# A change to a kernel

A Trainium2 kernel in raw Bass. Each change is traced through the code before it is run; then its result is given, and at the end why.

## The inputs

The reference program's inputs, by name, type and shape:

~~~text
x: float32 [16, 128, 128]
ctx_1024: float32 [16, 128, 128]
fside_Bx16xSxS2_0: float32 [16, 16, 128, 128]
L0_xattn_Wq: float32 [128, 128]
L0_xattn_bq: float32 [128]
L0_xattn_Wk: float32 [128, 128]
L0_xattn_bk: float32 [128]
L0_xattn_Wv: float32 [128, 128]
L0_xattn_bv: float32 [128]
L0_xattn_Wo: float32 [128, 128]
L0_xattn_bo: float32 [128]
L0_ffn_ln1_g: float32 [128]
L0_ffn_ln1_b: float32 [128]
L0_ffn_ln2_g: float32 [128]
L0_ffn_ln2_b: float32 [128]
L0_ffn_wq: float32 [128, 128]
L0_ffn_bq: float32 [128]
L0_ffn_wk: float32 [128, 128]
L0_ffn_bk: float32 [128]
L0_ffn_wv: float32 [128, 128]
L0_ffn_bv: float32 [128]
L0_ffn_wo: float32 [128, 128]
L0_ffn_bo: float32 [128]
L0_ffn_gate_w: float32 [128, 8]
L0_ffn_gate_b: float32 [8]
L0_ffn_w1: float32 [8, 128, 512]
L0_ffn_b1: float32 [8, 512]
L0_ffn_w2: float32 [8, 512, 128]
L0_ffn_b2: float32 [8, 128]
~~~

## The kernel

This version passes the check below. Parts that the changes do not touch are left out, as marked.

~~~python
import numpy as np
from contextlib import ExitStack
import concourse.bass as bass
from concourse import mybir
B, S, D = 16, 128, 128
NH, HD = 16, 8
E, F = 8, 512
FC = F // 128
EPS = 1e-5
SCALE = HD ** -0.5
G = 4
NG = NH // G
PAIR = 2 * S
VS = 16
MASKED = -1e30
NB = 3 * B
NP = NB // 2
FIRST_CROSS, FIRST_FFN = B, 2 * B
CROSS_PAIR, FFN_PAIR = B // 2, B
NRING, NBIAS, NVAUG, NBIASED = 4, 5, 8, 3
TILE = 128
NTILES = B * S // TILE + E - 1
TBUF = 4
WIDTH = 2 * D + 1
SELF, CROSS, FFN = 0, 1, 2
FIRST_STEP, LAST_STEP = 0, 1
BIAS_AT = {4: 16, 6: 17, 8: 18, 10: 19, 12: 20}
LAST_NORMS = {42: 0, 43: 1, 44: 2, 45: 3, 46: 4, 47: 5, 49: 6, 51: 7}
LAST_SLOT = 52
def layer(b):
    return b // B
def player(q):
    return 2 * q // B
def projected_first(b):
    c = b - 4 if b <= 35 else b - 3
    return c if FIRST_CROSS <= c < NB else None
def projected_second(b):
    return 32 if b == 35 else None
def pair_turns():
    turns = []
    for b in range(NB):
        if FIRST_CROSS <= b + 2 < NB:
            turns += [("max", b + 2, 0), ("max", b + 2, 1)]
        turns += [("exp", b, 0), ("exp", b, 1)]
    return {turn: n % 3 for n, turn in enumerate(turns)}
PAIR_BANKS = pair_turns()
def wait(eng, sem, value):
    if value > 0:
        eng.wait_ge(sem, value)
def build(nc, a, out):
    f32, bf16, i32 = mybir.dt.float32, mybir.dt.bfloat16, mybir.dt.int32
    ALU, ACT, AX = mybir.AluOpType, mybir.ActivationFunctionType, mybir.AxisListType
    ctx = ExitStack()
    with ctx:
        def sb(name, shape, dt=f32):
            return ctx.enter_context(nc.sbuf_tensor(name, shape, dt))
        def sem(name):
            return ctx.enter_context(nc.semaphore(name))
        def bank(name):
            return ctx.enter_context(nc.psum_tensor(name, [128, 512], f32))
# ... lines 61 to 71 left out
        kT = sb("kT", [128, NRING, PAIR])
        q_lane = sb("q_lane", [128, NRING, G, PAIR])
# ... lines 74 to 90 left out
        identb = sb("identb", [128, 128], bf16)
        causal = sb("causal", [128, G, S], bf16)
        pick = sb("pick", [128, G, S], bf16)
        zero = sb("zero", [128, 1])
# ... lines 95 to 112 left out
        before = sb("before", [128, 128])
# ... lines 114 to 134 left out
        pair_banks = ctx.enter_context(nc.psum_tensor("pair_banks", [128, 6, 512], f32))
# ... lines 136 to 140 left out
        att_scratch = nc.dram_tensor("att_scratch", (2, NH, S, HD), f32, kind="Internal").ap()
        routed = nc.dram_tensor("routed_rows", (NTILES * TILE, WIDTH), f32, kind="Internal").ap()
# ... lines 143 to 146 left out
        s_bias = [sem(f"bias_loaded{i}") for i in range(NBIAS)]
        s_lane = sem("lane_masks")
        s_pool_const = sem("pool_constants")
        s_ident = sem("identity_causal_zeros")
        s_dve_const = sem("dve_constants")
        s_wq = sem("wq_scaled")
        s_stats = sem("stats_ready")
        s_mv = sem("meanvar_ready")
        s_ve = sem("vareps_ready")
        s_rstd = sem("rstd_ready")
        s_shift = sem("norm_shift_ready")
        s_y = sem("ffn_input_ready")
        s_xn = sem("xn_ready")
        s_t = sem("transposed")
        s_hT = sem("hT_ready")
        s_qkp = sem("qk_products")
        s_selfT = sem("self_transposed_taken")
        s_qkT = sem("qk_taken")
        s_qlane = sem("queries_masked")
        s_klane = sem("keys_masked")
        s_resbias = sem("residual_biased")
        s_vp = sem("v_products")
        s_vself = sem("self_v_ready")
        s_v = sem("v_ready")
        s_mp = sem("max_products")
        s_mfree = sem("max_bank_read")
        s_rmax = sem("row_maxes")
        s_sub = sem("maxes_subtracted")
        s_mhi = sem("max_high_part")
        s_mparts = sem("max_parts")
        s_mtr = sem("max_transposed")
        s_maxT = sem("maxT_ready")
        s_e = sem("scores_ready")
        s_p = sem("probs_ready")
        s_pv = sem("outputs_added")
        s_out = sem("out_copied")
        s_otr = sem("out_transposed")
        s_inv = sem("rowsum_inverted")
        s_att = sem("attention_ready")
        s_attw = [sem(f"attention_written{i}") for i in range(2)]
        s_attr = [sem(f"attention_rows_loaded{i}") for i in range(2)]
        s_atr = sem("attention_transposed")
        s_attT = sem("attT_ready")
        s_oproj = sem("out_projected")
        s_res = sem("residual_done")
        s_g = sem("gate_products")
        s_logits = sem("logits_ready")
        s_hn2 = sem("hn2T_ready")
        s_rr = sem("rows_summed")
        s_chain = sem("gate_chain")
        s_onehot = sem("choices_ready")
        s_rank = sem("rank_products")
        s_route = sem("positions_ready")
        s_fill = sem("filler_written")
        s_routed = sem("rows_routed")
        s_values = [sem(f"values_loaded{i}") for i in range(TBUF)]
        s_residuals = [sem(f"residuals_loaded{i}") for i in range(TBUF)]
        s_stored = [sem(f"tile_stored{i}") for i in range(TBUF)]
        s_xT = sem("tile_transposed")
        s_tT = sem("hn2T_tile_ready")
        s_up = sem("hidden_products")
        s_w1 = sem("tile_w1_copied")
        s_midA = sem("first_half_rectified")
        s_midD = sem("second_half_rectified")
        s_dn = sem("expert_output")
        s_moe_out = sem("moe_ready")
        s_sum = sem("tile_summed")
        WEIGHTS = 15 * 16
        MOE_LOADS = (2 * E + 2) * 16
        block = ctx.enter_context(nc.Block())
        def tile_range(s, ahead):
            return 0 <= s + ahead < NTILES
        def norm_pair(q):
            return q - NP if q >= NP else None
        def prep_bank(q):
            return small if q == 1 else work
        def pair(kind, b, half):
            p = PAIR_BANKS[kind, b, half]
            return pair_banks[:, 2 * p:2 * p + 2, :]
        def bank_of(kind, b, g):
            return pair_banks[:, 2 * PAIR_BANKS[kind, b, g // 2] + g % 2, :]
        def pair_done(eng, q):
            if q < 0:
                return
            if player(q) == CROSS:
                eng.wait_ge(s_mp, 4 * (q - CROSS_PAIR) + 4)
            else:
                eng.wait_ge(s_e, 4 * q + 4)
        @block.sync
        def _(sp):
            xr = a["x"].rearrange("b s d -> s b d")
            def load_ctx(q):
                i, n = q % 2, 2 * q - B
                if q - 2 >= CROSS_PAIR:
                    sp.wait_ge(s_t, q - 1)
                sp.dma_start(ctx_in[:, i, :, :], a["ctx"][n:n + 2].rearrange("b s d -> s b d")).then_inc(s_ctx[i], 16)
            def load_expert(b):
                e = (b - FIRST_FFN - 1) // 2
                if b == FIRST_FFN + 1:
                    sp.wait_ge(s_mfree, 2 * B)
                if b % 2 == 1:
                    sp.dma_start(w1[:, e, :], a["w1"][e]).then_inc(s_moe, 16)
                else:
                    sp.dma_start(w2[:, e, :, :], a["w2"][e].rearrange("(c p) h -> p c h", p=128)).then_inc(s_moe, 16)
            def write_attention(c):
                sp.wait_ge(s_att, c + 1)
                if c - 2 >= FIRST_CROSS:
                    sp.wait_ge(s_attr[c % 2], 16 * ((c - 2 - B) // 2 + 1))
                sp.dma_start(att_scratch[c % 2].rearrange("h t d -> t h d"),
                             att[:, c % 2, :].rearrange("p (h d) -> p h d", d=HD)).then_inc(s_attw[c % 2], 16)
            def read_attention(c):
                sp.wait_ge(s_attw[c % 2], 16 * ((c - B) // 2 + 1))
                if c - 2 >= FIRST_CROSS:
                    sp.wait_ge(s_atr, c - 2 - B + 1)
                sp.dma_start(att_rows[:, c % 2, :],
                             att_scratch[c % 2].rearrange("h (a r) d -> (h a) (r d)", a=HD)).then_inc(s_attr[c % 2], 16)
            def write_filler(t):
                tiles = slice(t * 8, min(t * 8 + 8, NTILES))
                n = tiles.stop - tiles.start
                sp.wait_ge(s_pool_const, 8)
                sp.dma_start(routed.rearrange("(t p) w -> p t w", p=TILE)[:, tiles, :],
                             filler[:].unsqueeze(1).to_broadcast([128, n, WIDTH])).then_inc(s_fill, 16)
            weights = [(wx[k][:], a["w_" + k]) for k in wx]
            weights.append((cols[:], a["cols"]))
            weights += [(rows[:, i, :], a[k].partition_broadcast(128)) for i, k in enumerate(("xbv", "xbo", "fbv", "fbo"))]
            weights += [(gate_w[:, 0:E], a["gate_w"]), (gate_b[:], a["gate_b"].partition_broadcast(128))]
            def load_weights(first, last):
                for dst, src in weights[first:last]:
                    sp.dma_start(dst, src).then_inc(s_w, 16)
# ... lines 276 to 294 left out
            def load_values(i):
                wait(sp, s_xT, i + 1 - TBUF)
                sp.dma_start(tile_xn[:, i % TBUF, :],
                             routed[i * TILE:(i + 1) * TILE, 0:D]).then_inc(s_values[i % TBUF], 16)
            def load_residuals(i):
                wait(sp, s_stored[i % TBUF], i // TBUF * 16)
                sp.dma_start(tile_res[:, i % TBUF, :],
                             routed[i * TILE:(i + 1) * TILE, D:WIDTH]).then_inc(s_residuals[i % TBUF], 16)
# ... lines 303 to 310 left out
        def _(pool):
# ... lines 312 to 329 left out
            def mask_lanes(dst, src):
                return nc.gpsimd.tensor_tensor(dst, src.unsqueeze(1).to_broadcast([128, G, PAIR]),
                                               in_lane[:].unsqueeze(2).to_broadcast([128, G, PAIR]), ALU.mult)
            def self_queries(q):
                i = q % NRING
                pool.wait_ge(s_selfT, q + 1)
                pair_done(pool, q - NRING)
                mask_lanes(q_lane[:, i, :, :], kT[:, i, :]).then_inc(s_qlane, 1)
            def masked_keys(q):
                i = q % NRING
                pool.wait_ge(s_qkT, q - CROSS_PAIR + 1)
                pair_done(pool, q - NRING)
                mask_lanes(k_lane[:, i, :, :], kT[:, i, :]).then_inc(s_klane, 1)
            def masked_queries(q):
                i = q % NRING
                mask_lanes(q_lane[:, i, :, :], qT[:, i, :]).then_inc(s_qlane, 1)
            def subtract_maxes(b, half):
                i, u, two = b % NBIASED, 2 * (b - B) + half, slice(2 * half, 2 * half + 2)
                pool.wait_ge(s_rmax, u + 1)
                v = biased[:, i, two, :].rearrange("p g (h k) -> p (g h) k", k=S)
                nc.gpsimd.tensor_tensor(v, v, rowmax[:, b % 2, 8 * half:8 * half + 8].unsqueeze(2).to_broadcast([128, 8, S]),
                                        ALU.subtract).then_inc(s_sub, 1)
            def max_parts(b):
                i, n = b % 2, b - FIRST_FFN
                pool.wait_ge(s_mfree, 2 * (b - B) + 2)
                wait(pool, s_mtr, n)
                peak = rowmax[:, i, :].rearrange("p (g h) -> p g h", g=NG)
                parts = maxparts[:].rearrange("p (g c) -> p g c", g=NG)
                nc.gpsimd.tensor_copy(parts[:, :, 0:G], peak).then_inc(s_mhi, 1)
                pool.wait_ge(s_mhi, n + 1)
                nc.gpsimd.tensor_tensor(parts[:, :, G:2 * G], peak, parts[:, :, 0:G],
                                        ALU.subtract).then_inc(s_mparts, 1)
            def self_values(q):
                pool.wait_ge(s_xn, q + 1)
                wait(pool, s_pv, 2 * q - 6)
                for s in range(2):
                    last = nc.gpsimd.tensor_copy(vaug[:, (2 * q + s) % NVAUG, :, 0:3:2, 0:HD],
                                                 xn[:, q % 2, s, :].rearrange("p (h i d) -> p h i d", i=2, d=HD))
                last.then_inc(s_vself, 1)
            def cross_residuals(q):
                pool.wait_ge(s_xn, q + 1)
                for n in (2 * q - B, 2 * q - B + 1):
                    last = nc.gpsimd.tensor_tensor(x_sb[:, n, :], x_sb[:, n, :], rows[:, 1, :], ALU.add)
                last.then_inc(s_resbias, 1)
            def ffn_residuals(q):
                pool.wait_ge(s_rstd, q + 1)
                for s in range(2):
                    n = 2 * q - FIRST_FFN + s
                    last = nc.gpsimd.tensor_scalar(y_sb[:, n, :], x_sb[:, n, :], meanvar[:, q % 2, s, 0:1],
                                                   rstd[:, q % 2, 0, s:s + 1], ALU.subtract, ALU.mult)
                last.then_inc(s_y, 1)
                pool.wait_ge(s_y, q - FFN_PAIR + 1)
                for s in range(2):
                    n = 2 * q - FIRST_FFN + s
                    last = nc.gpsimd.tensor_tensor(y_sb[:, n, :], y_sb[:, n, :], rows[:, 3, :], ALU.add)
                last.then_inc(s_resbias, 1)
            def rows_sum(j):
                two = slice(2 * j, 2 * j + 2)
                nc.gpsimd.tensor_tensor(rows_out[:, two, D:2 * D], x_sb[:, two, :], y_sb[:, two, :],
                                        ALU.add).then_inc(s_rr, 1)
            nc.gpsimd.memset(ident[:], 0.0).then_inc(s_ident, 1)
            nc.gpsimd.memset(minus_half[:], -0.5).then_inc(s_ident, 1)
            nc.gpsimd.memset(causal[:], 0.0).then_inc(s_ident, 1)
            pool.wait_ge(s_ident, 3)
            nc.gpsimd.affine_select(out=ident[:], in_=ident[:], compare_op=ALU.not_equal, fill=1.0, base=0,
                                    pattern=[[-1, 128]], channel_multiplier=1).then_inc(s_ident, 1)
            nc.gpsimd.memset(in_head[:], 1.0).then_inc(s_lane, 1)
            pool.wait_ge(s_lane, 1)
            nc.gpsimd.affine_select(out=in_head[:], in_=in_head[:], compare_op=ALU.is_ge, fill=0.0, base=0,
                                    pattern=[[-HD, G], [-G * HD, NG]], channel_multiplier=1).then_inc(s_lane, 1)
            pool.wait_ge(s_lane, 2)
            nc.gpsimd.affine_select(out=in_head[:], in_=in_head[:], compare_op=ALU.is_ge, fill=0.0, base=HD - 1,
                                    pattern=[[HD, G], [G * HD, NG]], channel_multiplier=-1).then_inc(s_lane, 1)
            inverse_deviation(0)
            nc.gpsimd.affine_select(out=causal[:], in_=causal[:], compare_op=ALU.is_ge, fill=MASKED, base=0,
                                    pattern=[[0, G], [1, S]], channel_multiplier=-1).then_inc(s_ident, 1)
            inverse_deviation(1)
            pool.wait_ge(s_lane, 4)
# ... lines 408 to 434 left out
            for b in range(LAST_SLOT):
# ... lines 436 to 447 left out
                if b % 2 == 1 and q + 3 < NP:
                    if player(q + 3) == SELF:
                        self_queries(q + 3)
                    (self_values, cross_residuals, ffn_residuals)[player(q + 3)](q + 3)
                if b % 2 == 1 and q + 4 < NP:
                    inverse_deviation(q + 4)
                if maxes:
# ... lines 455 to 469 left out
            for n in range(B):
                nc.gpsimd.indirect_dma_start(
                    out=routed, out_offset=bass.IndirectOffsetOnAxis(ap=position_i[:, n:n + 1], axis=0),
                    in_=rows_out[:, n, :], in_offset=None).then_inc(s_routed, 16)
            for i in range(NTILES):
                buf = i % TBUF
                pool.wait_ge(s_sum, i + 1)
                nc.gpsimd.indirect_dma_start(
                    out=out.rearrange("b s d -> (b s) d"),
                    out_offset=bass.IndirectOffsetOnAxis(ap=tile_res[:, buf, :].bitcast(i32)[:, D:D + 1], axis=0),
                    in_=tile_res[:, buf, 0:D], in_offset=None,
                    bounds_check=B * S - 1, oob_is_err=False).then_inc(s_stored[buf], 16)
        @block.tensor
        def _(pe):
            def mm(o, lhsT, rhs, start=True, stop=True, **kw):
                return nc.tensor.matmul(o, lhsT, rhs, start=start, stop=stop, **kw)
            def tr(o, src, stop=True):
                return nc.tensor.matmul(o, src, ident[:], start=True, stop=stop, is_transpose=True)
            let_go = {}
            def claim(bank):
                if bank in let_go:
                    pe.wait_ge(*let_go[bank])
            def transposes(q):
                bk = prep_bank(q)
                claim("small" if q == 1 else "work")
                pe.wait_ge(s_xn, q + 1)
                for s in range(2):
# ... lines 497 to 501 left out
                last.then_inc(s_t, 1)
                if player(q) == SELF:
                    let_go["small" if q == 1 else "work"] = s_selfT, q + 1
                else:
                    let_go["work"] = s_hT, q - CROSS_PAIR + 1
            def qk_products(q):
                cross = player(q) == CROSS
                wq, wk = ("xq", "xk") if cross else ("fq", "fk")
                claim("work")
                pe.wait_ge(s_hT, q - CROSS_PAIR + 1)
                pe.wait_ge(s_wq, 2)
                mm(work[:, 0:PAIR], wx[wq][:], hT[:, 0, :])
                mm(work[:, PAIR:2 * PAIR], wx[wk][:], hT[:, 1 if cross else 0, :]).then_inc(s_qkp, 1)
                let_go["work"] = s_qkT, q - CROSS_PAIR + 1
            def v_products(q):
                cross = player(q) == CROSS
                claim("small")
                for s in range(2):
                    last = mm(small[:, s * S:(s + 1) * S], hT[:, 1 if cross else 0, s * S:(s + 1) * S],
                              wx["xv" if cross else "fv"][:])
                last.then_inc(s_vp, 1)
                let_go["small"] = s_v, q - CROSS_PAIR + 1
            def last_transposes(j):
                claim("work")
                pe.wait_ge(s_xn, NP + j + 1)
                for s in range(2):
                    last = tr(work[:, s * S:(s + 1) * S], rows_out[:, 2 * j + s, 0:D])
                last.then_inc(s_t, 1)
                let_go["work"] = s_hn2, j + 1
            def gate(j):
                claim("work")
                pe.wait_ge(s_hn2, j + 1)
                for s in range(2):
                    last = mm(work[:, s * S:(s + 1) * S], hn2T[:, j % 2, s * S:(s + 1) * S], gate_w[:])
                last.then_inc(s_g, 1)
                let_go["work"] = s_logits, j + 1
            def row_products(kind, b, still, moving, start):
                i, s = b // 2 % NRING, b % 2
                done = []
                for g in range(NG):
                    rows_of = slice(G * HD * g, G * HD * (g + 1))
                    done.append(mm(bank_of(kind, b, g).rearrange("p (h k) -> p h k", h=G),
                                   still[rows_of, i, s * S:(s + 1) * S], moving[rows_of, i, :, s * S:(s + 1) * S],
                                   start=start, stop=kind == "max" or layer(b) == SELF, tile_position=(G * HD * g, 0)))
                return done
            def self_scores(b):
                for g in range(NG):
                    if g % 2 == 0:
                        claim(PAIR_BANKS["exp", b, g // 2])
                    mm(bank_of("exp", b, g), identb[:], causal[:].rearrange("p g k -> p (g k)"), stop=False)
                pe.wait_ge(s_qlane, b // 2 + 1)
                done = row_products("exp", b, kT, q_lane, start=False)
                for half in range(2):
                    done[2 * half + 1].then_inc(s_e, 1)
                    let_go[PAIR_BANKS["exp", b, half]] = s_p, 2 * b + half + 1
            def cross_scores(b, half):
                claim(PAIR_BANKS["exp", b, half])
                pe.wait_ge(s_sub, 2 * (b - B) + half + 1)
                for g in (2 * half, 2 * half + 1):
                    for h in range(G):
                        last = tr(bank_of("exp", b, g)[:, h * S:(h + 1) * S],
                                  biased[:, b % NBIASED, g, h * S:(h + 1) * S])
                last.then_inc(s_e, 1)
                let_go[PAIR_BANKS["exp", b, half]] = s_p, 2 * b + half + 1
            def ffn_scores(b):
                for half in range(2):
                    claim(PAIR_BANKS["exp", b, half])
                pe.wait_ge(s_qlane, CROSS_PAIR + b // 2 - FFN_PAIR + 1)
                row_products("exp", b, kT, q_lane, start=True)
            def less_maxes(b):
                pe.wait_ge(s_maxT, b - FIRST_FFN + 1)
                for h in range(G):
                    for g in range(NG):
                        rows_of = slice(G * HD * g, G * HD * (g + 1))
                        last = mm(bank_of("exp", b, g)[:, h * S:(h + 1) * S], pick[rows_of, h, :],
                                  maxT[rows_of, b % 2, :], start=False, stop=h == G - 1, tile_position=(G * HD * g, 0))
                        if h == G - 1 and g % 2 == 1:
                            last.then_inc(s_e, 1)
                for half in range(2):
                    let_go[PAIR_BANKS["exp", b, half]] = s_p, 2 * b + half + 1
            def score_maxes(b):
                for half in range(2):
                    claim(PAIR_BANKS["max", b, half])
                pe.wait_ge(s_klane, b // 2 - CROSS_PAIR + 1)
                done = row_products("max", b, qT, k_lane, start=True)
                for half in range(2):
                    done[2 * half + 1].then_inc(s_mp, 1)
                    let_go[PAIR_BANKS["max", b, half]] = s_mfree, 2 * (b - B) + half + 1
            def max_transposed(b):
                claim("small")
                pe.wait_ge(s_mparts, b - FIRST_FFN + 1)
                nc.tensor.transpose(small[:].bitcast(bf16)[:, 0:128], maxparts[:], identb[:]).then_inc(s_mtr, 1)
                let_go["small"] = s_maxT, b - FIRST_FFN + 1
            def add_outputs(b):
                claim("work")
                pe.wait_ge(s_p, 2 * b + 2)
                if layer(b) == SELF:
                    pe.wait_ge(s_vself, b // 2 + 1)
                else:
                    pe.wait_ge(s_v, b // 2 - CROSS_PAIR + 1)
                for two in range(2):
                    for i in range(2):
                        for j in range(4):
                            v = vaug[:, b % NVAUG, 4 * two + j, :, :].rearrange("p i c -> p (i c)")
                            head = 2 * (4 * two + j) + i
                            last = mm(work[32 * j:32 * (j + 1), two * S:(two + 1) * S], v[:, VS * i:VS * (i + 2)],
                                      probs[:, b % 2, head // G, head % G * S:(head % G + 1) * S],
                                      start=i == 0, stop=i == 1, tile_position=(0, 32 * j))
                last.then_inc(s_pv, 1)
                let_go["work"] = s_out, b + 1
            def out_transposed(b):
                claim("small")
                pe.wait_ge(s_out, b + 1)
                for two in range(2):
                    last = tr(small[:, two * S:(two + 1) * S], outT[:, b % 2, two * S:(two + 1) * S])
                last.then_inc(s_otr, 1)
                let_go["small"] = s_att, b + 1
            def attention_transposed(b):
                claim("small")
                if layer(b) == CROSS:
                    pe.wait_ge(s_attr[b % 2], 16 * ((b - B) // 2 + 1))
                else:
                    pe.wait_ge(s_att, b + 1)
                tr(small[:, 0:S], (att_rows if layer(b) == CROSS else att)[:, b % 2, :]).then_inc(s_atr, 1)
                let_go["small"] = s_attT, b - B + 1
            def out_projected(b):
                claim("small")
                pe.wait_ge(s_attT, b - B + 1)
                last = mm(small[:, 0:D], attT[:], wx["xo" if layer(b) == CROSS else "fo"][:])
                last.then_inc(s_oproj, 1)
                let_go["small"] = s_res, b + 1
            pe.wait_ge(s_ident, 4)
            for q in range(3):
                transposes(q)
            pe.wait_ge(s_ident, 5)
            pe.wait_ge(s_dve_const, 2)
            for b in range(LAST_SLOT):
                q, c = b // 2, projected_first(b)
                values = b % 2 == 0 and CROSS_PAIR <= q + 2 < NP
                if FIRST_CROSS <= b + 2 < NB:
                    score_maxes(b + 2)
                if b < FIRST_CROSS:
                    self_scores(b)
                    if b >= 2:
# ... lines 646 to 659 left out
                else:
# ... lines 661 to 672 left out
                    if b < NB:
                        less_maxes(b)
                if c is not None and b < FIRST_FFN:
                    attention_transposed(c)
                if b % 2 == 1 and CROSS_PAIR <= q + 3 < NP:
                    qk_products(q + 3)
                if b % 2 == 0 and q + 3 < NP:
                    transposes(q + 3)
                if b >= FIRST_FFN and values:
                    attention_transposed(c)
                if c is not None:
                    out_projected(c)
                if projected_second(b) is not None:
                    attention_transposed(projected_second(b))
                    out_projected(projected_second(b))
# ... lines 688 to 695 left out
            def tile_transposed(i):
                pe.wait_ge(s_values[i % TBUF], i // TBUF * 16 + 16)
                wait(pe, s_tT, i - 1)
                tr((work, small)[i % 2][:, 0:S], tile_xn[:, i % TBUF, :]).then_inc(s_xT, 1)
            def hidden(i):
                pe.wait_ge(s_tT, i + 1)
                pe.wait_ge(s_w1, i + 1)
                wait(pe, s_midA, i - 1)
                wait(pe, s_midD, i - 1)
                for c in range(FC):
                    bk = (sbk, mbk)[c // 2][i % 2]
                    last = mm(bk[:, c % 2 * S:(c % 2 + 1) * S], w1_tile[:, i % 2, c * 128:(c + 1) * 128],
                              hn2T_tile[:, i % 2, :])
                last.then_inc(s_up, 1)
            def expert_output(i):
                e = pe.value_load(tile_expert_i[0:1, i:i + 1], min_val=0, max_val=E - 1)
                pe.wait_ge(s_midA, i + 1)
                pe.wait_ge(s_midD, i + 1)
                wait(pe, s_moe_out, i - 1)
                for c in range(FC):
                    last = mm(obk[i % 2][:, 0:D], midT[:, i % 2, c * S:(c + 1) * S],
                              w2[:, bass.ds(e, 1), c, :].rearrange("p o d -> p (o d)"), start=c == 0, stop=c == FC - 1)
                last.then_inc(s_dn, 1)
# ... lines 719 to 730 left out
        def _(act):
            def normalise(q):
                i, j, first = q % 2, norm_pair(q), 2 * q % B
                act.wait_ge(s_shift, q + 1)
                if j is None:
                    wait(act, s_t, q - 1)
                    if q >= 2 and player(q - 2) == SELF:
                        act.wait_ge(s_vself, q - 1)
                kind = 1 if j is None and player(q) == FFN else 0
                for s in range(2):
                    src = (x_sb if j is None else y_sb)[:, first + s, :]
                    dst = xn[:, i, s, :] if j is None else rows_out[:, 2 * j + s, 0:D]
                    last = nc.scalar.activation(dst, src, ACT.Identity, bias=shift[:, i, s:s + 1],
                                                scale=rstd[:, i, kind, s:s + 1])
                last.then_inc(s_xn, 1)
            def take_hT(q):
                act.wait_ge(s_t, q + 1)
                wait(act, s_vp, q - CROSS_PAIR)
                if player(q) == CROSS:
                    nc.scalar.copy(hT[:].rearrange("p a k -> p (a k)"), work[:]).then_inc(s_hT, 1)
                else:
                    nc.scalar.activation(hT[:, 0, :], work[:, 0:PAIR], ACT.Identity,
                                         bias=cols[:, 5:6], scale=cols[:, 4:5]).then_inc(s_hT, 1)
            def take_selfT(q):
                act.wait_ge(s_t, q + 1)
                pair_done(act, q - NRING)
                nc.scalar.copy(kT[:, q % NRING, :], prep_bank(q)[:, 0:PAIR]).then_inc(s_selfT, 1)
            def take_qk(q):
                first = 0 if player(q) == CROSS else 2
                act.wait_ge(s_qkp, q - CROSS_PAIR + 1)
                pair_done(act, q - NRING)
                for side, dst in enumerate((qT, kT)):
                    last = nc.scalar.activation(dst[:, q % NRING, :], work[:, side * PAIR:(side + 1) * PAIR],
                                                ACT.Identity, bias=cols[:, first + side:first + side + 1], scale=1.0)
                last.then_inc(s_qkT, 1)
            def exponentials(b, half):
                act.wait_ge(s_e, 2 * b + half + 1)
                wait(act, s_pv, b - 1)
                nc.scalar.activation(probs[:, b % 2, 2 * half:2 * half + 2, :], pair("exp", b, half), ACT.Exp,
                                     scale=1.0 if layer(b) == CROSS else SCALE).then_inc(s_p, 1)
            def take_out(b):
                act.wait_ge(s_pv, b + 1)
                wait(act, s_otr, b - 1)
                nc.scalar.copy(outT[:, b % 2, :], work[:, 0:2 * S]).then_inc(s_out, 1)
            def take_attT(b):
                act.wait_ge(s_atr, b - B + 1)
                nc.scalar.copy(attT[:], small[:, 0:S]).then_inc(s_attT, 1)
            def take_hn2T(j):
                act.wait_ge(s_t, NP + j + 1)
                nc.scalar.activation(hn2T[:, j % 2, :], work[:, 0:PAIR], ACT.Identity,
                                     bias=cols[:, 7:8], scale=cols[:, 6:7]).then_inc(s_hn2, 1)
            def load_bias(b):
                i = b % NBIAS
                if b - NBIAS >= FIRST_CROSS:
                    act.wait_ge(s_mfree, 2 * (b - NBIAS - B) + 2)
                nc.scalar.dma_start(bias_in[:, i, :, :],
                             a["bias"][b - B].rearrange("h q k -> q h k")).then_inc(s_bias[i], 16)
            normalise(0)
            normalise(1)
            take_selfT(0)
            normalise(2)
            take_selfT(1)
            take_selfT(2)
            for b in range(LAST_SLOT):
                q, c = b // 2, projected_first(b)
                if b % 2 == 0 and q + 3 < NP:
                    normalise(q + 3)
                if b in LAST_NORMS:
                    normalise(NP + LAST_NORMS[b])
                if b < FIRST_FFN:
                    exponentials(b, 0)
                if b in BIAS_AT:
                    load_bias(BIAS_AT[b])
                elif FIRST_CROSS <= b and b + NBIAS < FIRST_FFN:
                    load_bias(b + NBIAS)
                if b < FIRST_FFN:
                    exponentials(b, 1)
                if 0 <= b - 1 < NB:
                    take_out(b - 1)
                later = b % 2 == 0 and FIRST_FFN <= b and q + 2 < NP
                if c is not None and not later:
                    take_attT(c)
                if FIRST_FFN <= b < NB:
                    exponentials(b, 0)
                if b % 2 == 1 and CROSS_PAIR <= q + 3 < NP:
                    take_qk(q + 3)
                if b % 2 == 0 and q + 3 < NP:
                    if player(q + 3) == SELF:
                        take_selfT(q + 3)
                    else:
                        take_hT(q + 3)
                if c is not None and later:
                    take_attT(c)
                if FIRST_FFN <= b < NB:
                    exponentials(b, 1)
                if projected_second(b) is not None:
                    take_attT(projected_second(b))
                if b in LAST_NORMS:
                    take_hn2T(LAST_NORMS[b])
            def take_tile(i):
                act.wait_ge(s_xT, i + 1)
                wait(act, s_up, i - 1)
                nc.scalar.activation(hn2T_tile[:, i % 2, :], (work, small)[i % 2][:, 0:S], ACT.Identity,
                                     bias=cols[:, 7:8], scale=cols[:, 6:7]).then_inc(s_tT, 1)
            def rectify(i):
                e = act.value_load(tile_expert_i[0:1, i:i + 1], min_val=0, max_val=E - 1)
                act.wait_ge(s_up, i + 1)
                wait(act, s_dn, i - 1)
                for c in range(2):
                    last = nc.scalar.activation(midT[:, i % 2, c * S:(c + 1) * S], sbk[i % 2][:, c * S:(c + 1) * S],
                                                ACT.Relu, bias=b1_cols[:, bass.ds(e, 1), c], scale=1.0)
                last.then_inc(s_midA, 1)
            act.wait_ge(s_moe, MOE_LOADS)
            act.wait_ge(s_route, 1)
            take_tile(0)
            take_tile(1)
# ... lines 847 to 851 left out
        def _(dve):
            def norm_stats(q):
                j = norm_pair(q)
                rows_in = x_sb if j is None else y_sb
                first = 2 * q % B
                if q == 0:
                    dve.wait_ge(s_x[0], 16)
                elif q == 1:
                    dve.wait_ge(s_x[1], 16)
                elif q == 3:
                    dve.wait_ge(s_x[2], 16)
                if j is not None or player(q) != SELF:
                    dve.wait_ge(s_res, 2 * q - B + 2)
                wait(dve, s_xn, q - 1)
                wait(dve, s_mv, q)
                if FFN_PAIR <= q - 2 < NP:
                    dve.wait_ge(s_y, q - 2 - FFN_PAIR + 1)
                for s in range(2):
                    last = nc.vector.bn_stats(stats[:, s, :], rows_in[:, first + s, :])
                last.then_inc(s_stats, 1)
                dve.wait_ge(s_stats, q + 1)
                for s in range(2):
                    last = nc.vector.bn_aggr(meanvar[:, q % 2, s, :], stats[:, s, :])
                last.then_inc(s_mv, 1)
            def take_values(q):
                dve.wait_ge(s_vp, q - CROSS_PAIR + 1)
                wait(dve, s_pv, 2 * q - 6)
                row = rows[:, 0 if player(q) == CROSS else 2, :]
                for s in range(2):
                    last = nc.vector.tensor_tensor(vaug[:, (2 * q + s) % NVAUG, :, 0:3:2, 0:HD],
                                                   small[:, s * S:(s + 1) * S].rearrange("p (h i d) -> p h i d", i=2, d=HD),
                                                   row.rearrange("p (h i d) -> p h i d", i=2, d=HD), ALU.add)
                last.then_inc(s_v, 1)
            def row_maxes(b, half, step):
                i, u, two = b % NBIASED, 2 * (b - B) + half, slice(2 * half, 2 * half + 2)
                peak = rowmax[:, b % 2, 8 * half:8 * half + 8]
                banks = pair("max", b, half)
                if layer(b) == CROSS and step == FIRST_STEP:
                    if half == 0:
                        dve.wait_ge(s_bias[b % NBIAS], 16 * ((b - B) // NBIAS + 1))
                    dve.wait_ge(s_mp, u + 1)
                    if b - NBIASED >= FIRST_CROSS:
                        dve.wait_ge(s_e, 2 * (b - NBIASED) + half + 1)
                    nc.vector.tensor_tensor(biased[:, i, two, :], banks,
                                            bias_in[:, b % NBIAS, 8 * half:8 * half + 8, :].rearrange(
                                                "p (g h) k -> p g (h k)", g=2), ALU.add).then_inc(s_mfree, 1)
                elif layer(b) == CROSS:
                    dve.wait_ge(s_mfree, u + 1)
                    if b - 2 >= FIRST_CROSS:
                        dve.wait_ge(s_sub, u - 3)
                    nc.vector.tensor_reduce(peak, biased[:, i, two, :].rearrange("p g (h k) -> p (g h) k", k=S),
                                            AX.X, ALU.max).then_inc(s_rmax, 1)
                elif step == FIRST_STEP:
                    dve.wait_ge(s_mp, u + 1)
                    if b - 2 < FIRST_FFN:
                        dve.wait_ge(s_sub, 2 * (b - 2 - B) + half + 1)
                    else:
                        dve.wait_ge(s_mparts, b - 2 - FIRST_FFN + 1)
                    nc.vector.tensor_reduce(peak, banks.rearrange("p g (h k) -> p (g h) k", k=S),
                                            AX.X, ALU.max).then_inc(s_mfree, 1)
            def take_maxT(b):
                dve.wait_ge(s_mtr, b - FIRST_FFN + 1)
                if b - 2 >= FIRST_FFN:
                    dve.wait_ge(s_e, 2 * (b - 2) + 2)
                nc.vector.tensor_copy(maxT[:, b % 2, :], small[:].bitcast(bf16)[:, 0:128]).then_inc(s_maxT, 1)
            def take_logits(j):
                dve.wait_ge(s_g, j + 1)
                nc.vector.tensor_tensor(logits[:, 2 * j:2 * j + 2, :],
                                        work[:, 0:2 * S].rearrange("p (s e) -> p s e", s=2)[:, :, 0:E],
                                        gate_b[:].unsqueeze(1).to_broadcast([128, 2, E]), ALU.add).then_inc(s_logits, 1)
            def attention(b):
                dve.wait_ge(s_otr, b + 1)
                o = small[:, 0:2 * S].rearrange("p (h c) -> p h c", c=VS)
                nc.vector.reciprocal(rowsum_inv[:], o[:, :, HD]).then_inc(s_inv, 1)
                dve.wait_ge(s_inv, b + 1)
                if layer(b - 2) == CROSS:
                    dve.wait_ge(s_attw[b % 2], 16 * ((b - 2 - B) // 2 + 1))
                elif layer(b - 2) == FFN:
                    dve.wait_ge(s_atr, b - 2 - B + 1)
                nc.vector.tensor_tensor(att[:, b % 2, :].rearrange("p (h d) -> p h d", d=HD), o[:, :, 0:HD],
                                        rowsum_inv[:].unsqueeze(2).to_broadcast([128, NH, HD]),
                                        ALU.mult).then_inc(s_att, 1)
                if layer(b) == SELF:
                    dve.wait_ge(s_att, b + 1)
                    nc.vector.tensor_tensor(x_sb[:, b, :], x_sb[:, b, :], att[:, b % 2, :],
                                            ALU.add).then_inc(s_res, 1)
            def residual(b):
                res = x_sb if layer(b) == CROSS else y_sb
                dve.wait_ge(s_resbias, b // 2 - CROSS_PAIR + 1)
                dve.wait_ge(s_oproj, b - B + 1)
                r = res[:, b % B, :]
                nc.vector.tensor_tensor(r, small[:, 0:D], r, ALU.add).then_inc(s_res, 1)
            nc.vector.memset(vaug[:], 0.0).then_inc(s_chain, 1)
            dve.wait_ge(s_chain, 1)
            for i in (0, 2):
                last = nc.vector.memset(vaug[:, :, :, i, HD:HD + 1], 1.0)
            last.then_inc(s_dve_const, 1)
            norm_stats(0)
            dve.wait_ge(s_lane, 3)
            nc.vector.tensor_reduce(in_lane[:], in_head[:], AX.X, ALU.add).then_inc(s_lane, 1)
            dve.wait_ge(s_ident, 4)
            nc.vector.tensor_copy(identb[:], ident[:]).then_inc(s_dve_const, 1)
            norm_stats(1)
            norm_stats(2)
            for b in range(LAST_SLOT):
                q = b // 2
                maxes = FIRST_CROSS <= b + 2 < NB
                for c in (projected_first(b - 1), projected_second(b - 1)):
                    if c is not None:
                        residual(c)
                if b == 0:
                    norm_stats(3)
                if b in LAST_NORMS:
                    norm_stats(NP + LAST_NORMS[b])
                if maxes:
                    row_maxes(b + 2, 0, FIRST_STEP)
                if 0 <= b - 2 < NB:
                    attention(b - 2)
                if b == 4:
                    nc.vector.memset(maxparts[:], 0.0).then_inc(s_dve_const, 1)
                    nc.vector.memset(ones[:], 1.0).then_inc(s_dve_const, 1)
                    nc.vector.memset(gate_w[:, E:128], 0.0).then_inc(s_dve_const, 1)
                    nc.vector.memset(prefix[:], 0.0).then_inc(s_chain, 1)
                    nc.vector.memset(starts[:], 0.0).then_inc(s_chain, 1)
                if b == 8:
                    dve.wait_ge(s_w, WEIGHTS)
                    nc.vector.tensor_scalar(cols[:, 0:1], cols[:, 0:1], SCALE, None, ALU.mult).then_inc(s_wq, 1)
                    nc.vector.tensor_scalar(wx["xq"][:], wx["xq"][:], SCALE, None, ALU.mult).then_inc(s_wq, 1)
                    dve.wait_ge(s_dve_const, 5)
                    dve.wait_ge(s_wq, 2)
                    dve.wait_ge(s_pool_const, 10)
                    nc.vector.tensor_reduce(row_lane[:], in_row[:], AX.X, ALU.add).then_inc(s_dve_const, 1)
                    dve.wait_ge(s_dve_const, 6)
                    nc.vector.tensor_scalar(pick[:], row_lane[:].unsqueeze(2).to_broadcast([128, G, S]), -1.0, None,
                                            ALU.mult).then_inc(s_dve_const, 1)
                if FIRST_FFN <= b + 1 < NB:
                    take_maxT(b + 1)
                if maxes:
                    row_maxes(b + 2, 0, LAST_STEP)
                if b % 2 == 0 and CROSS_PAIR <= q + 2 < NP and b < FIRST_FFN:
                    take_values(q + 2)
                if b % 2 == 1 and q + 4 < NP:
                    norm_stats(q + 4)
                if maxes:
                    row_maxes(b + 2, 1, FIRST_STEP)
                    row_maxes(b + 2, 1, LAST_STEP)
                if b % 2 == 0 and CROSS_PAIR <= q + 2 < NP and b >= FIRST_FFN:
                    take_values(q + 2)
                if b in LAST_NORMS and LAST_NORMS[b] > 0:
                    take_logits(LAST_NORMS[b] - 1)
            take_logits(7)
            chain = [3]
            def link(ins):
                chain[0] += 1
                ins.then_inc(s_chain, 1)
                dve.wait_ge(s_chain, chain[0])
            over_b = lambda t: t.unsqueeze(1).to_broadcast([128, B, E])
            over_e = lambda t: t.unsqueeze(2).to_broadcast([128, B, E])
            dve.wait_ge(s_pool_const, 9)
            dve.wait_ge(s_logits, 8)
            link(nc.vector.tensor_reduce(best[:], logits[:], AX.X, ALU.max))
            link(nc.vector.tensor_tensor(is_best[:], logits[:], over_e(best[:]), ALU.is_equal))
            link(nc.vector.scalar_tensor_tensor(out=place[:], in0=is_best[:], scalar=-float(E), in1=over_b(expert_no[:]),
                                                op0=ALU.mult, op1=ALU.add))
            link(nc.vector.tensor_reduce(first_best[:], place[:], AX.X, ALU.min))
            nc.vector.scalar_tensor_tensor(
                out=onehot[:], in0=over_e(first_best[:]), scalar=float(E), in1=over_b(expert_no[:]),
                op0=ALU.add, op1=ALU.is_equal).then_inc(s_onehot, 1)
            dve.wait_ge(s_rank, 1)
            half_b, half_e = B // 2, E // 2
# ... lines 1022 to 1024 left out
            while step < B:
                link(nc.vector.tensor_tensor(prefix[:, 1 - i, half_b:, :], prefix[:, i, half_b:, :],
                                             prefix[:, i, half_b - step:half_b - step + B, :], ALU.add))
                i, step = 1 - i, step * 2
            link(nc.vector.tensor_tensor(over_end[:], prefix[:, i, half_b + B - 1, :].unsqueeze(2).to_broadcast([128, E, B]),
                                         tile_ends[:].unsqueeze(1).to_broadcast([128, E, B]), ALU.is_gt))
            link(nc.vector.tensor_reduce(starts[:, 0, half_e:], over_end[:], AX.X, ALU.add))
            j, step = 0, 1
            while step < E:
                link(nc.vector.tensor_tensor(starts[:, 1 - j, half_e:], starts[:, j, half_e:],
                                             starts[:, j, half_e - step:half_e - step + E], ALU.add))
                j, step = 1 - j, step * 2
            start = starts[:, j, half_e - 1:half_e - 1 + E]
            link(nc.vector.tensor_tensor(place_in[:], small[:, 0:B * E].rearrange("p (b e) -> p b e", e=E),
                                         prefix[:, i, half_b - 1:half_b - 1 + B, :], ALU.add))
            link(nc.vector.scalar_tensor_tensor(out=place[:], in0=over_b(start), scalar=float(TILE), in1=place_in[:],
                                                op0=ALU.mult, op1=ALU.add))
            link(nc.vector.tensor_tensor(place_in[:], place[:], onehot[:], ALU.mult))
            link(nc.vector.tensor_reduce(position[:], place_in[:], AX.X, ALU.add))
            link(nc.vector.tensor_copy(position_i[:], position[:]))
            link(nc.vector.tensor_tensor(started[:], tile_no[0:1, :].unsqueeze(2).to_broadcast([1, NTILES, E]),
                                         starts[0:1, j, half_e - 1:half_e - 1 + E].unsqueeze(1).to_broadcast([1, NTILES, E]),
                                         ALU.is_ge))
            link(nc.vector.tensor_reduce(tile_expert[:], started[:], AX.X, ALU.add))
            nc.vector.tensor_scalar(tile_expert_i[:], tile_expert[:], -1.0, None, ALU.add).then_inc(s_route, 1)
            dve.wait_ge(s_route, 1)
            dve.wait_ge(s_moe, MOE_LOADS)
            chosen = {}
            def copy_w1(i):
                e = chosen[i] = dve.value_load(tile_expert_i[0:1, i:i + 1], min_val=0, max_val=E - 1)
                wait(dve, s_up, i - 1)
                nc.vector.tensor_copy(w1_tile[:, i % 2, :],
                                      w1[:, bass.ds(e, 1), :].rearrange("p o f -> p (o f)")).then_inc(s_w1, 1)
            def rectify(i):
                e = chosen[i]
                dve.wait_ge(s_up, i + 1)
                wait(dve, s_dn, i - 1)
                for c in range(2, FC):
                    last = nc.vector.tensor_scalar(midT[:, i % 2, c * S:(c + 1) * S],
                                                   mbk[i % 2][:, (c - 2) * S:(c - 1) * S],
                                                   b1_cols[:, bass.ds(e, 1), c], 0.0, ALU.add, ALU.max)
                last.then_inc(s_midD, 1)
            def tile_summed(i):
                e = chosen[i]
                dve.wait_ge(s_dn, i + 1)
                wait(dve, s_sum, i - 1)
                nc.vector.tensor_tensor(moe[:, i % 2, :], obk[i % 2][:, 0:D],
                                        b2_rows[:, bass.ds(e, 1), :].rearrange("p o d -> p (o d)"),
                                        ALU.add).then_inc(s_moe_out, 1)
                dve.wait_ge(s_moe_out, i + 1)
                dve.wait_ge(s_residuals[i % TBUF], i // TBUF * 16 + 16)
                r = tile_res[:, i % TBUF, 0:D]
                nc.vector.tensor_tensor(r, r, moe[:, i % 2, :], ALU.add).then_inc(s_sum, 1)
            copy_w1(0)
            copy_w1(1)
# ... lines 1080 to 1086 left out
def kernel(**inputs):
# ... lines 1088 to 1104 left out
    aps = {k: nc.dram_tensor("in_" + k, v.shape, mybir.dt.from_np(v.dtype), kind="ExternalInput").ap()
           for k, v in arrays.items()}
    out = nc.dram_tensor("out", (B, S, D), mybir.dt.float32, kind="ExternalOutput").ap()
# ... lines 1108 to 1111 left out
~~~

## The check

Each version is built for the chip and then run in the instruction-level simulator with its race detector on. The run must end, and the outputs must be finite and agree with the reference within bounds. A version can fail by a data race, a semaphore race, a deadlock, NaN or inf, wrong values, a read of memory that it has not written, or a refusal by the build. The simulator fills memory that was never written with NaN and refuses most reads of bytes that still belong to an earlier tile.

## Change 1, to the kernel above

~~~diff
--- before.py
+++ after.py
@@ -177,6 +177,7 @@
         s_mtr = sem("max_transposed")
         s_maxT = sem("maxT_ready")
         s_e = sem("scores_ready")
+        s_masked = sem("second_half_masked")
         s_p = sem("probs_ready")
         s_pv = sem("outputs_added")
         s_out = sem("out_copied")
@@ -542,15 +543,15 @@
                     rows_of = slice(G * HD * g, G * HD * (g + 1))
                     done.append(mm(bank_of(kind, b, g).rearrange("p (h k) -> p h k", h=G),
                                    still[rows_of, i, s * S:(s + 1) * S], moving[rows_of, i, :, s * S:(s + 1) * S],
-                                   start=start, stop=kind == "max" or layer(b) == SELF, tile_position=(G * HD * g, 0)))
+                                   start=g >= 2 if start is None else start, stop=kind == "max" or layer(b) == SELF, tile_position=(G * HD * g, 0)))
                 return done
             def self_scores(b):
-                for g in range(NG):
-                    if g % 2 == 0:
-                        claim(PAIR_BANKS["exp", b, g // 2])
+                claim(PAIR_BANKS["exp", b, 0])
+                for g in range(2):
                     mm(bank_of("exp", b, g), identb[:], causal[:].rearrange("p g k -> p (g k)"), stop=False)
+                claim(PAIR_BANKS["exp", b, 1])
                 pe.wait_ge(s_qlane, b // 2 + 1)
-                done = row_products("exp", b, kT, q_lane, start=False)
+                done = row_products("exp", b, kT, q_lane, start=None)
                 for half in range(2):
                     done[2 * half + 1].then_inc(s_e, 1)
                     let_go[PAIR_BANKS["exp", b, half]] = s_p, 2 * b + half + 1
@@ -764,7 +765,10 @@
                                                 ACT.Identity, bias=cols[:, first + side:first + side + 1], scale=1.0)
                 last.then_inc(s_qkT, 1)
             def exponentials(b, half):
-                act.wait_ge(s_e, 2 * b + half + 1)
+                if layer(b) == SELF and half == 1:
+                    act.wait_ge(s_masked, b + 1)
+                else:
+                    act.wait_ge(s_e, 2 * b + half + 1)
                 wait(act, s_pv, b - 1)
                 nc.scalar.activation(probs[:, b % 2, 2 * half:2 * half + 2, :], pair("exp", b, half), ACT.Exp,
                                      scale=1.0 if layer(b) == CROSS else SCALE).then_inc(s_p, 1)
@@ -909,6 +913,12 @@
                         dve.wait_ge(s_mparts, b - 2 - FIRST_FFN + 1)
                     nc.vector.tensor_reduce(peak, banks.rearrange("p g (h k) -> p (g h) k", k=S),
                                             AX.X, ALU.max).then_inc(s_mfree, 1)
+            def mask_second_half(b):
+                dve.wait_ge(s_ident, 5)
+                dve.wait_ge(s_e, 2 * b + 2)
+                banks = pair("exp", b, 1)
+                nc.vector.tensor_tensor(banks, banks, causal[:].rearrange("p g k -> p (g k)").unsqueeze(1).to_broadcast(
+                    [128, 2, G * S]), ALU.add).then_inc(s_masked, 1)
             def take_maxT(b):
                 dve.wait_ge(s_mtr, b - FIRST_FFN + 1)
                 if b - 2 >= FIRST_FFN:
@@ -961,6 +971,8 @@
                         residual(c)
                 if b == 0:
                     norm_stats(3)
+                if b < FIRST_CROSS:
+                    mask_second_half(b)
                 if b in LAST_NORMS:
                     norm_stats(NP + LAST_NORMS[b])
                 if maxes:
~~~

### Trace

1. The hunks, in the diff's order.
 - New semaphore `s_masked`.
 - `row_products`: `start=g >= 2 if start is None else start`; touches the accumulate flags in `pair_banks`.
 - `self_scores`: the causal matmul runs only for g = 0, 1; the claim of the second bank pair moves behind it; `start=None` is passed.
 - `exponentials`: for SELF and half 1 the wait is on `s_masked` at b + 1 instead of `s_e` at 2b + 2.
 - New DVE helper `mask_second_half(b)`: waits `s_ident` 5 and `s_e` 2b + 2, adds `causal` in place into `pair("exp", b, 1)`, increments `s_masked`.
 - DVE loop: `if b < FIRST_CROSS: mask_second_half(b)`, after `norm_stats(3)` and ahead of `row_maxes(b + 2, 0, FIRST_STEP)` and `attention(b - 2)`.

2. Semaphore `s_masked`. Sixteen increments, one per b in 0..15, all from DVE in queue order. The only waiter is ACT, at b + 1, so a wait for b + 1 can be met only by the add of b. One more semaphore fits: the printed names and lists stay below the 256 that the Trainium skill's overview gives per NeuronCore, of which some are reserved. The name is new and does not shadow another.

3. The flags. Does any other caller of `row_products` change? `score_maxes` and `ffn_scores` pass `start=True`, which is not None and passes through. `self_scores` is the only None. For g = 0, 1 the flag is False and the product accumulates on the causal matmul that opened the bank with `start=True`. For g = 2, 3 it is True. Each g has its own 2 KiB bank through `bank_of`, and each product covers all 512 columns (G = 4 times 128 keys), so nothing unwritten is left for DVE to read and no group clears another's bits. `stop` is True for SELF. The flags are right.

4. Values and operands of the added add. `banks` is [128, 2, 512] fp32 in PSUM; `causal` is [128, 4, 128] bf16, flattened to [128, 512] and broadcast to [128, 2, 512]. The shapes agree. One input lies in PSUM and one in SBUF, within the single PSUM input that the PSUM page allows VectorE, and the output is fp32, a 4-byte write. `identb.T @ causal` is `causal`, so the old matmul and the new add put the same mask in the same columns: 0 or about -1e30. The Exp scaled by SCALE gives 0 where masked. The fifth `s_ident` increment is on the affine_select that fills `causal`, and DVE waits for 5. The operands are legal and the numbers hold.

5. Order of accesses on the second pair. PE writes; `done[3].then_inc(s_e, 1)` gives 2b + 2; DVE adds; `s_masked` gives b + 1; ACT reads; `s_p` gives 2b + 2; the next claimant waits for that `s_p`. While DVE adds, ACT may read half 0, which lies in other banks. `s_e` 2b + 1 and 2b + 2 come from PE matmuls, which complete in program order by the tensor engine page. No unordered pair appears here.

6. First trips, for waiting cycles. Slot 0: DVE runs `norm_stats(3)`, then `mask_second_half(0)`, waiting `s_e >= 2`. PE's `self_scores(0)` claims pairs with no holder yet and waits `s_qlane >= 1`. The Pool lines that issue the first masked queries are left out. The fifth `s_ident` increment follows `inverse_deviation(0)`, whose body is also left out, while all three opening statistics precede DVE's loop. Nothing printed makes slot 0 wait on later DVE work.

 Slot 1: turns are n = 2 and 3 on pairs 2 and 0. Pair 0 was exp(0, 0), released by `s_p` 1, which needs only ACT and `s_e` 1.

 Slot 2: turns n = 4 and 5, released by exp(0, 1), which needs `s_masked` 1, already past in DVE's queue, and by exp(1, 0). These claims need only masks of earlier slots.

7. Middle trip, b = 6: turns n = 12 and 13, pairs 0 and 1, previously exp(4, 1) (n = 9) and exp(5, 0) (n = 10). The first needs `s_masked` 5, from DVE slot 4. DVE sits in slot 6 waiting `s_e >= 14`; PE reaches it without DVE's slot 6. `attention(4)` now follows the mask in that slot, but PE issues `self_scores(b)` before the rest of its slot, so the outputs work comes later on PE. The slot's omitted lines 646 to 659 lie after `self_scores(b)`.

8. Trip b = 14, where the max products start: `FIRST_CROSS <= b + 2` holds at 16. Turns from `pair_turns`: b = 0..13 contribute two each, n = 0..27. For b = 14: ("max", 16, 0) is n = 28, pair 1; ("max", 16, 1) is n = 29, pair 2; ("exp", 14, 0) is n = 30, pair 0; ("exp", 14, 1) is n = 31, pair 1. So exp(14, 1) takes the pair that max(16, 0) has just used.

 PE order in slot 14: `score_maxes(b + 2)` first, which records `let_go[PAIR_BANKS["max", b, half]] = s_mfree, 2 * (b - B) + half + 1`, hence `let_go[1] = s_mfree, 1`. Then `self_scores(14)`: claim of pair 0 (exp(13, 1), `s_p` 28), two causal matmuls, then `claim(PAIR_BANKS["exp", b, 1])`, which is `pe.wait_ge(s_mfree, 1)`. All `row_products`, and so `s_e` 29 and 30, stand behind that wait.

9. Who increments `s_mfree` first? Only `row_maxes` on DVE does, in its `FIRST_STEP` branches, and the first such call is `row_maxes(16, 0, FIRST_STEP)` in DVE slot 14 under `if maxes:`. In the new loop `mask_second_half(14)` stands ahead of it, with `dve.wait_ge(s_e, 2 * b + 2)`, i.e. 30.

 Can `s_e` reach 30 otherwise? Its increments come in `self_scores`, `cross_scores` and `less_maxes`, all in PE's queue. Slots 0..13 give 28; 29 and 30 are PE slot 14's, behind the claim.

 PE waits for `s_mfree` 1 from DVE, and DVE waits for `s_e` 30 from PE. Each wait is in front of the other's increment in an in-order stream. The cycle closes on every schedule. Before the change DVE reached the row maxes without waiting for slot 14's scores, so PE's same claim was released.

10. Last trip, b = 15: exp(15, 1) is n = 35, pair 2, and max(17, 0) is n = 32, also pair 2. The same cycle would form, if slot 15 were reached.

11. Weighing. Flags, shapes, mask values, semaphore count and the PE, DVE, ACT, PE hand-over of the banks all hold, and no printed line gives a race or a refusal ahead of slot 14. The forecast is a deadlock at b = 14: `mask_second_half(14)` waits for scores whose bank pair only the following `row_maxes(16, 0, FIRST_STEP)` can free. It does not depend on timing or on the omitted lines.

Verdict before the run: it deadlocks (chance of passing: 2 in 100).

### Result

The version deadlocked.

~~~text
DeadlockException: Deadlock detected!
simulate(): machine quiescent with 7 timeline(s) still parked — deadlock:
  Core 0: PE waits for DVE, DVE waits for PE.
  Core 0: PE is stuck at I-1564 (EventSemaphore, just before kernel.py:486): max_bank_read (Sem136) is 0 and must be >= 1. DVE I-6678 (TensorTensor, kernel.py:899) would add 1, but comes 2 instructions after I-6675, where DVE is stuck; 63 more instructions would add to it.
  Core 0: DVE is stuck at I-6675 (TensorTensor, kernel.py:920): scores_ready (Sem143) is 28 and must be >= 30. PE I-1566 (Matmult, kernel.py:486) would add 1, but comes 2 instructions after I-1564, where PE is stuck; 67 more instructions would add to it.
  Core 0: SP is stuck at I-77 (DMACopy, kernel.py:243): transposed (Sem124) is 10 and must be >= 11. PE I-1601 (Matmult, kernel.py:488) would add 1, but comes 31 instructions after I-1564, where PE is stuck; 21 more instructions would add to it.
  Core 0: PL is stuck at I-467 (TensorTensor, kernel.py:351): row_maxes (Sem137) is 0 and must be >= 1. DVE I-6686 (TensorReduce, kernel.py:906) would add 1, but comes 6 instructions after I-6675, where DVE is stuck; 31 more instructions would add to it.
  Core 0: ACT is stuck at I-5225 (EventSemaphore, just before kernel.py:773): scores_ready (Sem143) is 28 and must be >= 29. PE I-1566 (Matmult, kernel.py:486) would add 1, but comes 2 instructions after I-1564, where PE is stuck; 67 more instructions would add to it.
~~~

## Trying a fix

Step 9 found it: max_bank_read 0 of 1 holds PE at `claim(PAIR_BANKS["exp", b, 1])`, while scores_ready 28 of 30 holds DVE in `mask_second_half(14)`. The mask must follow `row_maxes(b + 2, 0, FIRST_STEP)`, which frees that pair; this also cures slot 15.

~~~diff
--- before.py
+++ after.py
@@ -972,10 +972,10 @@
                 if b == 0:
                     norm_stats(3)
-                if b < FIRST_CROSS:
-                    mask_second_half(b)
                 if b in LAST_NORMS:
                     norm_stats(NP + LAST_NORMS[b])
                 if maxes:
                     row_maxes(b + 2, 0, FIRST_STEP)
+                if b < FIRST_CROSS:
+                    mask_second_half(b)
                 if 0 <= b - 2 < NB:
                     attention(b - 2)
~~~

In slot 14 the row maxes need only `score_maxes(16)`, issued before `self_scores(14)`, so `s_mfree` 1 arrives and scores follow. Slot 15 frees pair 2 with `s_mfree` 3 likewise; its other pair claims rest on `s_mfree` 2, `s_p` 29 and `s_p` 30, none behind its mask. Slots 0 to 13 keep their order. The remaining risk is a fault hidden behind the deadlock, in left-out lines or the values; it weighs little. Chance of passing: 91 in 100.

The patched version passed the check.

The pass confirms that the new order breaks the cycle in slots 14 and 15; the patched version was not run on a chip. It cures the fault and keeps the change whole. It gives up only the masks' place ahead of the first-half biased add there. "need only `score_maxes(16)`" is false: `row_maxes(16, 0, FIRST_STEP)` also waits for `s_bias[1]` at 16, loaded from ACT slot 4.

## Why change 1 failed

The deciding rule comes from the code: an engine's wait must not stand in its stream ahead of an increment that the awaited producer needs before it can signal. Before the change DVE had no wait on `s_e` for a SELF slot, and ACT alone read those scores. A chip would hang as well (not run); the Trainium skill's page on debugging hangs lists an unsatisfiable set of semaphore waits as a usual cause.

The trace in hindsight. The forecast was right, and by the real cause: steps 8 and 9 decide the case and hold. Turns 12 and 13 of step 7 and turns 32 and 35 of step 10 agree with `pair_turns`. One detail is false: step 3 calls the 512 columns of a SELF product 4 times 128 keys, but the moving operand is `q_lane`, so they are queries and the keys are the partitions. The count of 512, and so the point about the flags, stands.

Step 6 left the opening of the Pool stream to left-out lines; the run reaching slot 14 settles that no cycle stood before it. The patched version's pass supports steps 3 and 4 on flags and mask values in the simulator. The trace named no second fault, and none showed once the deadlock was gone.

To carry over. When a new wait is added to an engine's stream, list the increments that this engine makes behind it, and check whether the awaited producer, directly or through another engine, needs one of them first, here through the claim of a bank. Run the slot where a second user of the rotating banks begins (here b = 14), not only the first trips.
